# A change to a kernel

A Trainium2 kernel in Tile for eight cores. Each change is traced through the code before it is run; then its result is given, and at the end why.

## The inputs

From the reference program:

~~~python
kernel_name = 'mk_conv_seq_d2_conv_nchw192_914bc8'
~~~

The reference program's inputs, by name, type and shape, before any split over the cores:

~~~text
x: bfloat16 [8, 192, 64, 64]
L0_conv_ln_w: bfloat16 [192]
L0_conv_ln_b: bfloat16 [192]
L0_conv_in_proj_w: bfloat16 [384, 192]
L0_conv_conv_w: bfloat16 [192, 1, 3, 3]
L0_conv_conv_b: bfloat16 [192]
L0_conv_x_proj_w: bfloat16 [4, 20, 192]
L0_conv_dt_proj_w: bfloat16 [4, 192, 12]
L0_conv_dt_proj_b: bfloat16 [4, 192]
L0_conv_A_log: bfloat16 [4, 192, 4]
L0_conv_Ds: bfloat16 [4, 192]
L0_conv_out_norm_w: bfloat16 [192]
L0_conv_out_norm_b: bfloat16 [192]
L0_conv_out_proj_w: bfloat16 [192, 192]
L1_conv_g_w: bfloat16 [96, 192]
L1_conv_g_b: bfloat16 [96]
L1_conv_theta_w: bfloat16 [96, 192]
L1_conv_theta_b: bfloat16 [96]
L1_conv_phi_w: bfloat16 [96, 192]
L1_conv_phi_b: bfloat16 [96]
L1_conv_W_w: bfloat16 [192, 96]
L1_conv_W_b: bfloat16 [192]
~~~

## The kernel

This version passes the check below. Parts that the changes do not touch are left out, as marked.

~~~python
from contextlib import ExitStack
import ml_dtypes
import numpy as np
from concourse import mybir
from concourse.kernels.custom_comms.mesh import tile_mesh_allgather_device
BF = mybir.dt.bfloat16
F32 = mybir.dt.float32
I32 = mybir.dt.int32
AF = mybir.ActivationFunctionType
OP = mybir.AluOpType
AX = mybir.AxisListType
ET = mybir.EngineType
SLOTS = [0, 2, 1, 3]
# ... lines 14 to 16 left out
def _consts():
    c = {}
    c["ident"] = np.eye(128)
    c["ones"] = np.ones((128, 256)) / 192.0
    rep = np.zeros((128, 4, 128))
    for s in range(4):
        for n in range(4):
            for d in range(32):
                rep[32 * s + d, s, 32 * n + d] = 1
    c["rep"] = rep.reshape(128, 512)
    ssum = np.zeros((128, 32))
    for n in range(4):
        for d in range(32):
            ssum[32 * n + d, d] = 1
    c["ssum"] = ssum
    selbc = np.zeros((128, 4, 128))
    for i, (k, r) in enumerate(((0, 12), (0, 16), (2, 12), (2, 16))):
# ... lines 34 to 39 stand in the diff
    c["blk"] = blk
    ua = np.zeros((128, 4, 64))
    for j in range(4):
        for s in range(2):
            for d in range(32):
                ua[32 * j + d, j, 32 * s + d] = 1
    c["ua"] = ua.reshape(128, 256)
    ub = np.zeros((128, 2, 2, 64))
    for h in range(2):
        for j in range(2):
            for s in range(2):
                for d in range(32):
                    ub[64 * h + 32 * j + d, h, j, 32 * s + d] = 1
    c["ub"] = ub.reshape(128, 256)
    return c
def kernel(tc, ins, outs):
    nc = tc.nc
    out = outs[0]
    bf = ml_dtypes.bfloat16
    W = {
        k[3:].replace("conv_", "", 1): v[tuple(slice(None) for _ in v.shape)] for k, v in ins.items() if k != "x"
    }
    xv = ins["x"].rearrange("b c h w -> (b c) (h w)")
    ov = out.rearrange("b c h w -> b c (h w)")
# ... lines 64 to 73 stand in the diff
    C = {}
    o = 0
    for k in cs_:
        C[k] = ctile[:, o : o + cs_[k].shape[1]]
        o += cs_[k].shape[1]
    ident = C["ident"]
    ones = C["ones"].rearrange("p (s m) -> p s m", s=2)
    rep = C["rep"].rearrange("p (k m) -> p k m", k=4)
    selbc = C["selbc"].rearrange("p (k m) -> p k m", k=4)
    ua = C["ua"].rearrange("p (k m) -> p k m", k=4)
    ub = C["ub"].rearrange("p (h j m) -> p h j m", h=2, j=2)
    uA = P.tile([128, 4096], BF, name="uA")
    uB = P.tile([128, 2048], BF, name="uB")
    xdbl = P.tile([128, 4096], BF, name="xdbl")
    zdram = nc.dram_tensor("zscratch", [6, 128, 1024], BF)
    wx = P.tile([128, 2, 128], BF, name="wx")
# ... lines 90 to 93 left out
    wdt = P.tile([128, 6, 4, 32], BF, name="wdt")
    V1 = P.tile([128, 56], F32, name="V1")
    Aneg = P.tile([128, 24], F32, name="Aneg")
    VA = P.tile([128, 2, 8], F32, name="VA")
# ... lines 98 to 107 left out
    dselA = P.tile([128, 128], BF, name="dselA")
    dselB = P.tile([128, 2, 64], BF, name="dselB")
    def full_mm(os_, w, cs, rAs, rB, hs=(0, 1)):
        for o, rA in zip(os_, rAs):
            mm(o, w[:, 0, cs], rA, start=True, stop=False)
        for o, h in zip(os_, hs):
            hr = slice(64 * h, 64 * h + 64)
            mm(o, w[hr, 1, cs], rB[hr, :], start=False, stop=True)
    def halves(p):
        return [p[:, 0:512], p[:, 512:1024]]
    ysball = P.tile([128, 6144], BF, name="ysball")
    ysb = [ysball[:, 1024 * j : 1024 * j + 1024] for j in range(6)]
    xhA = [ysball[:, 2048 + 1024 * i : 3072 + 1024 * i].rearrange("p (h l) -> p h l", h=2) for i in range(4)]
# ... lines 121 to 127 stand in the diff
    QD = top.enter_context(tc.sbuf_pool(name="dt", bufs=2))
# ... lines 129 to 140 stand in the diff
            mm(p[:, 512 * e : 512 * e + 512], selbc[:, 2 * s + w, :], xd(s, 2 * c2 + e), start=True, stop=True)
        copy((Bs, Cs)[w][s][:, 1024 * c2 : 1024 * c2 + 1024], p[:])
    with tc.sbuf_pool(name="pre1", bufs=1) as Q1, tc.sbuf_pool(name="pre", bufs=2) as Q:
        xA, xB, warm = Bs[1], Cs[1][:, 0:2048], Cs[1][:, 2048:2560]
        diag = Cs[2][:, 0:2304].rearrange("p (a t m) -> p a t m", a=2, t=9)
        t_in = [Bs[3][:, 256 * m : 256 * m + 256] for m in range(3)]
        t_q = [Bs[3][:, 768 + 256 * m : 1024 + 256 * m] for m in range(3)]
        winr = Bs[3][:, 1536:2304].rearrange("p (s m) -> p s m", s=2)
        t_w = Bs[3][:, 2304:2496].rearrange("p (s m) -> p s m", s=2)
        t_or = Bs[3][:, 2496:2880].rearrange("p (s m) -> p s m", s=2)
        S3 = Bs[3][0:2, 2880:2976]
        wzrep = Cs[3][:, 0:1536].rearrange("p (s j q d) -> p s j q d", s=2, j=6, q=4)
        wo_t = [Cs[3][:, 1536 + 768 * a : 2304 + 768 * a].rearrange("p (j q d) -> p j q d", j=6, q=4) for a in range(2)]
        wdup = Cs[3][:, 3072:3328].rearrange("p (s m) -> p s m", s=2)
        wo_r = [t.rearrange("p (j c) -> p j c", j=6) for t in (Cs[3][:, 3328:4096], Bs[3][:, 2976:3744])]
# ... lines 156 to 159 left out
        nc.scalar.dma_start(out=ctile[:, 0:384], in_=nc.inline_tensor(call[:, 0:384].copy(), name="cst")[:, :])
        cst = nc.inline_tensor(call[:, 384:].copy(), name="cst2")
# ... lines 162 to 192 left out
        nc.gpsimd.memset(wdt[:], 0.0)
# ... lines 194 to 203 left out
        for r, nm in ((0, "out_norm_w"), (6, "out_norm_b")):
            nc.sync.dma_start(
                out=S1[r : r + 6, :].rearrange("j (q d) -> j q d", q=4),
                in_=W[nm].rearrange("(j d) -> j d", j=6).unsqueeze(1).to_broadcast([6, 4, 32]),
            )
        for s, k in enumerate(SLOTS):
# ... lines 210 to 221 left out
        def tr(o, i):
            n = i.shape[0]
            nc.tensor.transpose(o, i, ident[0:n, 0:n])
        def small():
            return PSY.tile([128, 512], F32, name="sm", tag="y")
        def put(t, rows, dst, col, dup=nc.vector.tensor_copy, evac=nc.vector.tensor_copy):
# ... lines 228 to 231 left out
            evac(
                dst[:, :, col : col + rows], pb[:, 0:256].rearrange("p (s m) -> p s m", s=2)[:, :, 0:rows]
            )
        allm = slice(0, 128)
        fill = []
        mub, cA, cB, sA, sB, rsd = {}, {}, {}, {}, {}, {}
        def M(i):
            p = big()
            full_mm(halves(p), ones, allm, [xAh[:, h, 512 * i : 512 * i + 512] for h in range(2)], xB[:, 512 * i : 512 * i + 512])
            mub[i] = Q.tile([128, 2, 512], BF, name="mub")
            nc.scalar.copy(mub[i][:].rearrange("p h c -> p (h c)"), p[:])
# ... lines 243 to 265 left out
        def I(i):
            pa = big()
            full_mm(halves(pa), win, slice(0, 128), [xhA[i][:, 0, :], xhA[i][:, 1, :]], xhB[i])
            nc.scalar.activation(
# ... lines 270 to 272 left out
                bias=ibias[:, 0:1],
# ... lines 274 to 289 left out
        def vecs(r):
# ... lines 291 to 295 left out
            nc.vector.tensor_copy(VA[:, :, 0:r], VAb[:, :, 0:r])
        def w_in(m, eng=nc.vector):
            if m < 2:
                put(t_in[m], 128, winr, 128 * m)
            else:
                put(t_in[m], 128, winr, 128 * m, nc.gpsimd.tensor_copy, nc.scalar.copy)
            ms = slice(128 * m, 128 * m + 128)
            for s in range(2):
                eng.tensor_scalar(win[:, s, ms], winr[:, s, ms], VA[:, s, 0:1], None, OP.mult)
        def b_in():
# ... lines 306 to 310 left out
            nc.vector.tensor_copy(
                t[:].rearrange("p s (r m) -> p s r m", r=2), winr[:, :, 128:192].unsqueeze(2).to_broadcast([128, 2, 2, 64])
# ... lines 313 to 317 left out
        def w_zrep():
            t = wzrep
            for s in range(2):
                nc.gpsimd.tensor_copy(
                    t[:, s], winr[:, s, 192:384].rearrange("p (j d) -> p j d", j=6).unsqueeze(2).to_broadcast([128, 6, 4, 32])
                )
        def b_z():
            t = wzrep
            p = small()
            for j in range(6):
                mm(p[:, j : j + 1], t[:, 0, j].rearrange("p q d -> p (q d)"), VAb[:, 0, 1:2], start=j == 0, stop=False, skip_group_check=True)
            for j in range(6):
                mm(p[:, j : j + 1], t[0:64, 1, j].rearrange("p q d -> p (q d)"), VAb[0:64, 1, 1:2], start=False, stop=j == 5, skip_group_check=True)
            nc.scalar.copy(zbias[:], p[:, 0:6])
        def taps(a):
            for t9 in range(9):
                nc.gpsimd.tensor_scalar(diag[:, a, t9, :], ident[:], cwf[:, a, t9 : t9 + 1], None, OP.mult)
        def w_x():
            put(t_x, 128, wx, 0, nc.gpsimd.tensor_copy, nc.scalar.copy)
        def w_dt():
# ... lines 338 to 340 left out
            for s, k in enumerate(SLOTS):
                rs = slice(32 * k, 32 * k + 32)
                nc.scalar.copy(wdt[rs, :, s, :], pb[rs, 0:192].rearrange("p (j d) -> p j d", j=6))
        def w_a():
# ... lines 345 to 349 left out
            nc.scalar.copy(V1[:], pb[:, 0:56])
            nc.scalar.activation(Aneg[:], V1[:, 32:56], AF.Exp)
            nc.vector.tensor_scalar(Aneg[:], Aneg[:], -1.0, -1.0e36, OP.mult, OP.max)
        def w_vec():
            pb = small()[:].bitcast(BF)
            tr(pb[0:96, 0:2], S3)
            nc.scalar.copy(V3b[:], pb[0:96, 0:2])
# ... lines 357 to 360 left out
            nc.scalar.copy(wwT[0:96, :], pb[0:96, 0:192])
        def w_q(m):
            put(t_q[m], 96, (wth, wph, wg)[m], 0, nc.gpsimd.tensor_copy, nc.scalar.copy)
        def w_rb():
            for a in range(2):
# ... lines 366 to 371 left out
                nc.scalar.activation(rbias[:, a : a + 1], p[:, 0:1], AF.Identity, bias=VA[:, a, 3:4])
        def w_d():
            nc.vector.reduce_sum(dsum[:], VA[:, :, 4:8], axis=AX.X)
            nc.gpsimd.tensor_scalar(dselA[:], ident[:], dsum[:, 0:1], None, OP.mult)
            nc.gpsimd.tensor_scalar(dselB[:].rearrange("p h c -> p (h c)"), ident[:], dsum[:, 1:2], None, OP.mult)
        def w_copies():
            for a, rows in ((0, 128), (1, 64)):
                nc.gpsimd.tensor_copy(
                    wo_t[a][0:rows],
                    t_or[0:rows, a, :].rearrange("c (j d) -> c j d", j=6).unsqueeze(2).to_broadcast([rows, 6, 4, 32]),
                )
        def w_out(a):
# ... lines 384 to 386 left out
                tr(pb[:, 128 * j : 128 * j + rows], wo_t[a][0:rows, j, :, :].rearrange("c q d -> c (q d)"))
            wo_s = wo_r[a][:, :, 0:rows]
            nc.scalar.copy(wo_s, pb[:, 0:768].rearrange("p (j c) -> p j c", j=6)[:, :, 0:rows])
            for dst, v0 in ((wow, 0), (wob, 6)):
                nc.gpsimd.tensor_tensor(
                    dst[:, :, 128 * a : 128 * a + rows],
                    wo_s,
# ... lines 394 to 399 stand in the diff
            for e in es:
                c = 2 * c2 + e
                for t9 in range(9):
                    dy, dx = divmod(t9, 3)
                    mm(
                        p[:, 512 * e : 512 * e + 512],
                        diag[:, a, t9, :],
                        pad[:, 8 * c + dy : 8 * c + dy + 8, dx : dx + 64],
                        start=t9 == 0,
                        stop=t9 == 8,
                    )
# ... lines 411 to 417 stand in the diff
            for t9 in range(9):
                dy, dx = divmod(t9, 3)
                w, v = cwf[:, a, t9 : t9 + 1], pad[:, r0 + dy : r0 + dy + nr, dx : dx + 64]
                if t9 == 0:
                    eng.tensor_scalar(acc[:], v, w, None, OP.mult)
                else:
# ... lines 424 to 448 stand in the diff
        nc.vector.tensor_copy(warm[0:1, 0:1], p[0:1, 0:1])
        vecs(2)
        M(0)
        w_in(0)
        S(0)
        M(1)
        w_in(1)
# ... lines 456 to 486 left out
        fill += [lambda: w_in(2, nc.gpsimd), w_vec, lambda: (w_zrep(), w_q(0)), lambda: w_q(1), lambda: w_q(2)]
        fill += [lambda: w_out(0), lambda: w_out(1), w_rb, b_z]
        conv(1, 0)
        conv(0, 1)
        silu_ew(0, 40, 8, aA)
        xproj(0)
        conv(0, 2, (0,))
# ... lines 494 to 500 stand in the diff
        conv(0, 3, (0,))
        silu_ew(0, 56, 8, aA2)
        xproj(2)
        xproj(3)
        col_order(2)
        col_order(3)
    with tc.sbuf_pool(name="scan", bufs=2) as Q:
        dts, dtus = {}, {}
        units = []
        for j in range(6):
            for s in range(4):
# ... lines 512 to 526 stand in the diff
            cs = slice(192 + 32 * j, 224 + 32 * j)
            for half in range(2):
                for c in range(2):
                    for q in range(4):
                        i, h = 2 * (q % 2) + c, q // 2
                        o = p[32 * q : 32 * q + 32, 512 * c : 512 * c + 512]
                        hr = slice(64 * h, 64 * h + 64)
                        if half == 0:
# ... lines 535 to 541 stand in the diff
            if c2 == 0:
# ... lines 543 to 629 stand in the diff
            if s == 0 and n == 0:
# ... lines 631 to 670 stand in the diff
                    if j == 5 and c == 1:
                        nc.vector.tensor_copy(o, yp[c][:])
                    else:
                        nc.scalar.copy(o, yp[c][:])
        extra = {u: [] for u in range(-4, NU + 2)}
        for k in range(3):
            extra[9 + 4 * k] += [lambda k=k: (zgate(2 * k), zgate(2 * k + 1))]
        for j in range(1, 6):
            b0 = 8 * (j - 1)
# ... lines 680 to 690 stand in the diff
        th = Bs[3][0:97, :].rearrange("p (i h c) -> p i h c", i=4, h=2)
        ph = uA[0:97, :].rearrange("p (i h c) -> p i h c", i=4, h=2)
        gT = xdbl[:, 0 : 32 * 97].rearrange("p (m o) -> p m o", o=97)
        def A1(h, i):
            return x1A[:, 2048 * h + 512 * i : 2048 * h + 512 * i + 512]
        def B1(i):
            return x1B[:, 512 * i : 512 * i + 512]
        yc = [Cs[0][:, 1024 * j : 1024 * j + 1024] for j in range(4)] + [Bs[1][:, 1024 * j : 1024 * j + 1024] for j in range(2)]
        sq = [Bs[1][:, 2048 + 1024 * j : 3072 + 1024 * j] for j in range(2)] + [
            Cs[1][:, 1024 * j : 1024 * j + 1024] for j in range(4)
        ]
        lv = Bs[2][:, 0:2048].bitcast(F32)
        rs_ = Bs[2][:, 2048:3072]
        mub = Bs[2][:, 3072:4096]
        st = {}
        mus, vars_, pas, pbs = {}, {}, {}, {}
        def reload():
            st["xA"], st["xB"] = dts[4], Bs[0][:, 2048:4096]
            st["zs"] = [dtus[4][:, 1024 * j : 1024 * j + 1024] for j in range(4)]
            st["zs"] += [Bs[0][:, 1024 * j : 1024 * j + 1024] for j in range(2)]
            for j in range(6):
                nc.sync.dma_start(out=st["zs"][j], in_=zdram[j])
            nc.sync.dma_start(out=st["xA"][:], in_=xv[0:128, :])
            for h in range(2):
                nc.sync.dma_start(out=st["xB"][64 * h : 64 * h + 64, :], in_=xv[128:192, 2048 * h : 2048 * h + 2048])
        def shift(i):
            zs = st["zs"]
            c = i % 2
            cs = slice(512 * c, 512 * c + 512)
            hq = [(h, slice(32 * (2 * h + i // 2), 32 * (2 * h + i // 2) + 32)) for h in range(2)]
            xa = st["xA"][:].rearrange("p (h l) -> p h l", h=2)[:, :, 512 * i : 512 * i + 512]
            xb = st["xB"][:, 512 * i : 512 * i + 512]
            p = big()
            for h, qs in hq:
                mm(p[:, 512 * h : 512 * h + 512], ident, xa[:, h, :], start=True, stop=False)
            for j in range(6):
                for h, qs in hq:
                    mm(p[:, 512 * h : 512 * h + 512], wob[qs, j, 0:128], zs[j][qs, cs], start=False, stop=j == 5)
            nc.scalar.copy(xa, p[:].rearrange("p (h l) -> p h l", h=2))
            p = big()
            for h, qs in hq:
                hs = slice(64 * h, 64 * h + 64)
                mm(p[hs, 512 * h : 512 * h + 512], ident[:, hs], xb, start=True, stop=False)
            for j in range(6):
                for h, qs in hq:
                    hs = slice(64 * h, 64 * h + 64)
                    mm(p[hs, 512 * h : 512 * h + 512], wob[qs, j, 128:192], zs[j][qs, cs], start=False, stop=j == 5)
            for h, qs in hq:
                hs = slice(64 * h, 64 * h + 64)
                nc.scalar.copy(xb[hs, :], p[hs, 512 * h : 512 * h + 512])
        def mean(js):
            if js[0] == 0:
                p = big()
                for c in range(2):
                    mus[c] = p[:, 512 * c : 512 * c + 512]
            for c in range(2):
                for j in js:
                    mm(mus[c], C["blk"], ysb[j][:, 512 * c : 512 * c + 512], start=j == 0, stop=j == 5)
            if js[-1] == 5:
                for c in range(2):
                    nc.scalar.copy(mub[:, 512 * c : 512 * c + 512], mus[c])
        def cut(c):
            return slice(512 * c, 512 * c + 512)
        def center(c, act):
            cs = cut(c)
            for j in range(6):
                nc.vector.tensor_tensor(yc[j][:, cs], ysb[j][:, cs], mub[:, cs], OP.subtract)
                if j in act:
                    nc.scalar.activation(sq[j][:, cs], yc[j][:, cs], AF.Square)
                else:
                    nc.vector.tensor_tensor(sq[j][:, cs], yc[j][:, cs], yc[j][:, cs], OP.mult)
        def gate(c, gp):
            for j in range(6):
                eng = nc.gpsimd if j in gp else nc.vector
                eng.tensor_tensor(ysb[j][:, cut(c)], yc[j][:, cut(c)], st["zs"][j][:, cut(c)], OP.mult)
        def var(c):
            cs = cut(c)
            v = PSY.tile([128, 512], F32, name="var", tag="y")
            for j in range(6):
                mm(v[:], C["blk"], sq[j][:, cs], start=j == 0, stop=j == 5)
            nc.scalar.activation(lv[:, cs], v[:], AF.Ln, bias=eps[:])
            nc.scalar.activation(rs_[:, cs], lv[:, cs], AF.Exp, scale=-0.5)
        def scale(c):
            for j in JO:
                nc.vector.tensor_tensor(ysb[j][:, cut(c)], ysb[j][:, cut(c)], rs_[:, cut(c)], OP.mult)
        def tiles(c):
            for i in (c, c + 2):
                for h in range(2):
                    q = 2 * h + i // 2
                    yield i, h, slice(32 * q, 32 * q + 32)
        def startA(c):
            for i in (c, c + 2):
                pas[i] = big()
                for h in range(2):
                    xa = st["xA"][:, 2048 * h + 512 * i : 2048 * h + 512 * i + 512]
                    mm(pas[i][:, 512 * h : 512 * h + 512], ident, xa, start=True, stop=False)
        def startB(c):
            p = big()
            for n, i in enumerate((c, c + 2)):
                pbs[i] = p[:, 512 * n : 512 * n + 512]
                for h in range(2):
                    hs = slice(64 * h, 64 * h + 64)
                    xb = st["xB"][:, 512 * i : 512 * i + 512]
                    mm(pbs[i][hs, :], ident[:, hs], xb, start=True, stop=False, skip_group_check=True)
        def projA(c, w, src, stop):
            for j in JO:
                for i, h, qs in tiles(c):
                    o = pas[i][:, 512 * h : 512 * h + 512]
                    mm(o, w[qs, j, 0:128], src[j][qs, cut(c)], start=False, stop=stop and j == 2)
        def projB(c, w, src, stop):
            for j in JO:
                for i, h, qs in tiles(c):
                    o = pbs[i][64 * h : 64 * h + 64, :]
                    mm(o, w[qs, j, 128:192], src[j][qs, cut(c)], start=False, stop=stop and j == 2, skip_group_check=True)
        JO = (3, 4, 5, 0, 1, 2)
        def residA(c):
            for n, i in enumerate((c, c + 2)):
                o, p = x1Ah[:, :, 512 * i : 512 * i + 512], pas[i][:].rearrange("p (h l) -> p h l", h=2)
                if n == 0:
                    nc.scalar.copy(o, p)
                else:
                    nc.vector.tensor_copy(o, p)
        def residB(c):
            nc.vector.tensor_copy(B1(c), pbs[c])
            nc.scalar.copy(B1(c + 2), pbs[c + 2])
        def heads(i):
            p, p2 = big(), big()
# ... lines 818 to 821 left out
            for w, pp in ((wth, p), (wph, p2)):
                for h in range(2):
                    hr = slice(64 * h, 64 * h + 64)
                    mm(pp[0:96, 512 * h : 512 * h + 512], w[hr, 1, :], B1(i)[hr, :], start=False, stop=True)
            nc.vector.tensor_scalar(th[0:96, i, :, :].rearrange("p h c -> p (h c)"), p[0:96, :], V3[:, 0:1], None, OP.add)
            nc.scalar.copy(ph[0:96, i, :, :].rearrange("p h c -> p (h c)"), p2[0:96, :])
            g = [PSY.tile([128, 512], F32, name="g", tag="y") for h in range(2)]
            for part in range(2):
                for m in range(4):
                    ms = slice(128 * m, 128 * m + 128)
                    for h in range(2):
                        hr = slice(64 * h, 64 * h + 64)
                        o = g[h][:, 96 * m : 96 * m + 96]
                        if part == 0:
                            mm(o, a[h][:, ms], wg[:, 0, :], start=m == 0, stop=False, skip_group_check=True)
                        else:
                            mm(o, B1(i)[hr, ms], wg[hr, 1, :], start=False, stop=m == 3, skip_group_check=True)
            for h in range(2):
                t0 = 8 * i + 4 * h
                o, p = gT[:, t0 : t0 + 4, 0:96], g[h][:, 0:384].rearrange("p (m o) -> p m o", m=4)
                if h:
                    nc.scalar.copy(o, p)
                else:
                    nc.vector.tensor_copy(o, p)
        extra[41] += [reload, lambda: nc.gpsimd.memset(gT[:, :, 96:97], 1.0)]
# ... lines 847 to 890 stand in the diff
        center(0, range(6))
        var(0)
        center(1, (3, 4, 5))
        gate(0, (0, 1, 2))
        startB(0)
        projB(0, wob, st["zs"], False)
        scale(0)
# ... lines 898 to 901 left out
        scale(1)
# ... lines 903 to 913 left out
    with tc.sbuf_pool(name="att2", bufs=2) as Q, tc.sbuf_pool(name="att3", bufs=1) as Q1:
        thf, phf = Bs[3][0:97, :], uA[0:97, :]
# ... lines 916 to 920 left out
        CH = [(256 * c, (0, 1)) for c in range(6)] + [(256 * c, (h,)) for c in (6, 7) for h in range(2)]
        def scores(c, b, kk):
            c0, hs = CH[c]
            w = 256 * len(hs)
            nk = 1024 // w
            p = big()
            for e in range(nk):
                m = key(b * nk + e)
                mm(
                    p[:, w * e : w * e + w],
                    phf[0:kk, 128 * m : 128 * m + 128],
                    th[0:kk, c0 // 512, hs[0] : hs[-1] + 1, c0 % 512 : c0 % 512 + 256],
# ... lines 933 to 935 left out
            e_ = Q.tile([128, 1024], BF, name="e", bufs=4)
            nc.scalar.activation(e_[:], p[:], AF.Exp)
            return e_
        def values(yq, c, b, e_):
            ns = 2 * len(CH[c][1])
            nk, w = 8 // ns, 128 * ns
            for e in range(nk):
                n = b * nk + e
                for s in range(ns):
                    mm(
# ... lines 946 to 950 left out
                        skip_group_check=True,
                    )
        def norm(c, yq):
            c0, hs = CH[c]
            ns = 2 * len(hs)
            yv = yq[:].rearrange("p (s o) -> p s o", s=4)[:, 0:ns, :]
            sm = sums[:, c0 // 64 + 2 * hs[0] :][:, 0:ns]
            nc.vector.tensor_copy(sm.unsqueeze(2), yv[:, :, 96:97])
            rc = Q.tile([128, 4], F32, name="rc")
            nc.vector.reciprocal(rc[:, 0:ns], sm)
            yn = Q.tile([128, 4, 96], BF, name="yn")
            nc.vector.tensor_tensor(
                yn[:, 0:ns, :], yv[:, :, 0:96], rc[:, 0:ns].unsqueeze(2).to_broadcast([128, ns, 96]), OP.mult
            )
            return yn
        def flip(c, yq, yn):
            ns = 2 * len(CH[c][1])
            yb = yq[:].bitcast(BF)
            for s in range(ns):
                nc.tensor.transpose(yb[0:96, 128 * s : 128 * s + 128], yn[:, s, :], ident[:])
            yt = Q.tile([96, 512], BF, name="yt")
            nc.vector.tensor_copy(yt[:, 0 : 128 * ns], yb[0:96, 0 : 128 * ns])
            return yt
        def outA(c, o, yt, mine):
            c0, hs = CH[c]
            w = 256 * len(hs)
            mm(o[:, 0:w], wwT[0:96, 0:128], yt[:, 0:w], start=True, stop=True)
            nc.vector.scalar_tensor_tensor(
# ... lines 979 to 981 left out
                x1Ah[:, hs[0] : hs[-1] + 1, c0 : c0 + 256],
                OP.add,
                OP.add,
            )
        def outB(c, o, yt, mine):
            c0, hs = CH[c]
# ... lines 988 to 990 left out
            rs = slice(64 * hs[0], 64 * hs[-1] + 64)
            nc.vector.scalar_tensor_tensor(
                mine[rs, w : w + 256], o[rs, 0:256], rbias[rs, 1:2], x1B[rs, c0 : c0 + 256], OP.add, OP.add
# ... lines 994 to 996 left out
        def send(c, mine, flagged):
            c0, hs = CH[c]
# ... lines 999 to 1009 left out
            for n, h in enumerate(hs):
                l0 = 2048 * h + c0
# ... lines 1012 to 1019 left out
        def attend(kk, check):
            LAG = 2
            steps = [(c, b) for c, (c0, hs) in enumerate(CH) for b in range(8 * len(hs))]
            es, yqs, st = {}, {}, {}
            todo = {}
            with tc.manual_schedule(engines={ET.PE, ET.Activation}):
                for t in range(len(steps) + LAG + 16):
# ... lines 1027 to 1031 left out
                    if 0 <= v < len(steps):
# ... lines 1033 to 1036 left out
                        if b == 8 * len(CH[c][1]) - 1:
                            late = c >= len(CH) - 2
                            def s1(c=c):
                                st[c] = {"yn": norm(c, yqs[c]), "mine": Q.tile([128, 770], BF, name="mine")}
                            def s2(c=c):
# ... lines 1042 to 1086 left out
~~~

## The check

Each version is built for the chip and then run in the instruction-level simulator with its race detector on. The run must end, and the outputs must be finite and agree with the reference within bounds. A version can fail by a data race, a semaphore race, a deadlock, NaN or inf, wrong values, a read of memory that it has not written, or a refusal by the build. The simulator fills memory that was never written with NaN and refuses most reads of bytes that still belong to an earlier tile. Tile gives a tile its slot at its first write; tiles of one tag take their slots in the order in which the code first writes them, while other ready work may be reordered; a deadlock over slots is found when the kernel is built. The race detector takes semaphore waits and drains, with what follows from them, as order. Queue order serves between TensorE's matmuls and transposes, except in the row-tile case below; on another engine it does not order a compute instruction's write after an earlier compute instruction's read, whatever the distance. It also counts as data races, when nothing orders them, two engines on one PSUM bank and 32-partition quadrant, reads included; two matmuls from different row tiles of one tiling mode into one bank and quadrant; and two Pool instructions in which different Q7 cores both read or both write the same 16 partitions, the cores being counted from each operand's start partition. A wait on an engine's compute instruction covers its earlier compute instructions. Most reads of SBUF or PSUM bytes last written under another tensor's name are refused, padding included.

## Change 1, to the kernel above

~~~diff
--- before.py
+++ after.py
@@ -34,6 +34,11 @@
         for n in range(4):
             selbc[32 * k + r + n, i, 32 * n : 32 * n + 32] = 1
     c["selbc"] = selbc.reshape(128, 512)
+    selcb = np.zeros((128, 128))
+    for i in range(4):
+        for n in range(4):
+            selcb[4 * i + n, 32 * i : 32 * i + 32] = 1
+    c["selcb"] = selcb
     blk = np.zeros((128, 128))
     for q in range(4):
         blk[32 * q : 32 * q + 32, 32 * q : 32 * q + 32] = 1 / 192.0
@@ -64,10 +69,13 @@
     mm = nc.tensor.matmul
     top = ExitStack()
     P = top.enter_context(tc.sbuf_pool(name="pers", bufs=1))
-    PS = top.enter_context(tc.psum_pool(name="psb", bufs=3))
+    PS = top.enter_context(tc.psum_pool(name="psb", bufs=2))
+    PB = top.enter_context(tc.psum_pool(name="pbp", bufs=1))
     PSY = top.enter_context(tc.psum_pool(name="psy", bufs=2))
+    turn = {"n": 0, "of": 3}
     def big():
-        return PS.tile([128, 1024], F32, name="big")
+        turn["n"] += 1
+        return (PB if turn["n"] % turn["of"] == 2 else PS).tile([128, 1024], F32, name="big", tag="big")
     cs_ = _consts()
     call = np.concatenate([cs_[k] for k in cs_], axis=1).astype(bf)
     ctile = P.tile([128, call.shape[1]], BF, name="consts")
@@ -121,7 +129,7 @@
     xhB_ = P.tile([128, 2048], BF, name="xhB")
     xhB = [xhB_[:, 512 * i : 512 * i + 512] for i in range(4)]
     win = P.tile([128, 2, 384], BF, name="win")
-    xdram = nc.dram_tensor("xscratch", [4, 8, 4096], BF)
+    xdram = nc.dram_tensor("xscratch", [2, 4, 4, 4096], BF)
     QB = top.enter_context(tc.sbuf_pool(name="bc", bufs=1))
     Bs = [QB.tile([128, 4096], BF, name=f"B{s}") for s in range(4)]
     Cs = [QB.tile([128, 4096], BF, name=f"C{s}") for s in range(4)]
@@ -129,12 +137,17 @@
     top_manual = ExitStack()
     top_manual.enter_context(tc.manual_schedule(engines={ET.PE, ET.Activation, ET.DVE, ET.Pool, ET.SP}))
     xdV = Bs[2]
-    uAV = uA[:].rearrange("p (h w) -> p w h", h=64)
-    uBV = uB[:].rearrange("p (h w) -> p w h", h=32)
-    def order(flat, vert, s, c):
-        return flat[:, 512 * c : 512 * c + 512] if s < 2 else vert[:, 8 * c : 8 * c + 8, :]
+    def rowv(t):
+        return t.rearrange("p (a h w) -> p h w a", a=2, w=32)
+    def colv(t):
+        return t.rearrange("p (a h b w) -> p b w a h", a=2, b=2, w=32)
+    def order(t, s, c):
+        par, q = (c // 4) ^ (s % 2), c % 4
+        if s < 2:
+            return t[:, 2048 * par + 512 * q : 2048 * par + 512 * q + 512]
+        return colv(t)[:, par, 8 * q : 8 * q + 8]
     def xd(s, c):
-        return order(xdbl, xdbl[:].rearrange("p (h w) -> p w h", h=64), s, c)
+        return order(xdbl[:], s, c)
     def bc_pe(s, w, c2, copy):
         p = big()
         for e in range(2):
@@ -394,6 +407,13 @@
                     V1[:, v0 : v0 + 6].unsqueeze(2).to_broadcast([128, 6, rows]),
                     OP.mult,
                 )
+        def unrow(dst, r0, nr, v, a):
+            nc.scalar.activation(
+                dst[:].rearrange("p (a h w) -> p a h w", a=2, w=32)[:, :, r0 : r0 + nr, :],
+                v.rearrange("p r (w a) -> p a r w", a=2),
+                AF.Silu,
+                bias=VA[:, a, 2:3],
+            )
         def conv(a, c2, es=(0, 1)):
             pad, dst = ((padA, uA), (padB, uB))[a]
             p = big()
@@ -411,7 +431,7 @@
                 if fill:
                     fill.pop(0)()
             n = 512 * len(es)
-            nc.scalar.activation(dst[:, 1024 * c2 : 1024 * c2 + n], p[:, 0:n], AF.Silu, bias=VA[:, a, 2:3])
+            unrow(dst, 16 * c2, 8 * len(es), p[:, 0:n].rearrange("p (r w) -> p r w", w=64), a)
         def conv_ew(eng, a, r0, nr):
             pad = (padA, padB)[a]
             acc = Q1.tile([128, nr, 64], F32, name=f"acc{a}{r0}")
@@ -424,25 +444,26 @@
                     eng.scalar_tensor_tensor(acc[:], v, w, acc[:], OP.mult, OP.add)
             return acc
         def silu_ew(a, r0, nr, acc):
-            dst = (uA, uB)[a]
-            nc.scalar.activation(
-                dst[:, 64 * r0 : 64 * (r0 + nr)], acc[:].rearrange("p r c -> p (r c)"), AF.Silu, bias=VA[:, a, 2:3]
-            )
+            unrow((uA, uB)[a], r0, nr, acc[:], a)
         def xproj(c2):
             p = big()
-            cs = [slice(512 * c, 512 * c + 512) for c in (2 * c2, 2 * c2 + 1)]
             hr = slice(64 * (c2 // 2), 64 * (c2 // 2) + 64)
             for e in range(2):
-                mm(p[:, 512 * e : 512 * e + 512], wx[:, 0, :], uA[:, cs[e]], start=True, stop=False)
+                c0 = 2048 * e + 512 * c2
+                mm(p[:, 512 * e : 512 * e + 512], wx[:, 0, :], uA[:, c0 : c0 + 512], start=True, stop=False)
             for e in range(2):
-                c0 = 1024 * (c2 % 2) + 512 * e
+                c0 = 1024 * e + 512 * (c2 % 2)
                 mm(p[:, 512 * e : 512 * e + 512], wx[hr, 1, :], uB[hr, c0 : c0 + 512], start=False, stop=True)
-            nc.scalar.copy(xdbl[:, 1024 * c2 : 1024 * c2 + 1024], p[:])
+            nc.scalar.copy(
+                xdbl[:].rearrange("p (a l) -> p a l", a=2)[:, :, 512 * c2 : 512 * c2 + 512],
+                p[:].rearrange("p (a l) -> p a l", a=2),
+            )
         def col_order(c2):
-            nc.vector.tensor_copy(
-                xdV[:].rearrange("p (w h) -> p h w", h=64)[:, 16 * c2 : 16 * c2 + 16, :],
-                xdbl[:, 1024 * c2 : 1024 * c2 + 1024].rearrange("p (h w) -> p h w", w=64),
-            )
+            for b in range(2):
+                nc.vector.tensor_copy(
+                    xdV[:].rearrange("p (b w a h) -> p b w a h", b=2, a=2, h=32)[:, b, :, :, 8 * c2 : 8 * c2 + 8],
+                    colv(xdbl[:])[:, b, :, :, 8 * c2 : 8 * c2 + 8],
+                )
         p = big()
         for _ in range(7):
             mm(p[:, 0:512], warm[:, 0:128], warm, start=True, stop=True)
@@ -494,7 +515,7 @@
         silu_ew(1, 16, 16, aB)
         xproj(1)
         for w in range(2):
-            for c2 in range(2):
+            for c2 in (0, 2):
                 bc_pe(0, w, c2, nc.vector.tensor_copy)
         col_order(0)
         col_order(1)
@@ -512,15 +533,19 @@
                 for n, g in enumerate((1, 0) if s % 2 else (0, 1)):
                     units.append((j, s, g, n))
         NU = len(units)
-        def to_dram(ks):
-            for k in ks:
-                src = xdbl if k % 2 == 0 else xdV
-                nc.sync.dma_start(out=xdram[k], in_=src[32 * k + 12 : 32 * k + 20, :])
+        def to_dram(ss):
+            for s in ss:
+                k = SLOTS[s]
+                src = (xdbl if s < 2 else xdV)[32 * k + 12 : 32 * k + 20, :]
+                for f in range(2):
+                    a = f ^ (s % 2)
+                    nc.sync.dma_start(
+                        out=xdram[:, s, :, 2048 * f : 2048 * f + 2048], in_=src[:, 2048 * a : 2048 * a + 2048]
+                    )
         def bc(s, w):
             for n in range(4):
-                r = 4 * w + n
                 nc.sync.dma_start(
-                    out=(Bs, Cs)[w][s][32 * n : 32 * n + 32, :], in_=xdram[SLOTS[s], r : r + 1, :].to_broadcast([32, 4096])
+                    out=(Bs, Cs)[w][s][32 * n : 32 * n + 32, :], in_=xdram[w, s, n : n + 1, :].to_broadcast([32, 4096])
                 )
         def zgate(j):
             p = big()
@@ -535,7 +560,7 @@
                             mm(o, win[:, 0, cs], xhA[i][:, h, :], start=True, stop=False)
                         else:
                             mm(o, win[hr, 1, cs], xhB[i][hr, :], start=False, stop=True)
-            z = Q.tile([128, 1024], BF, name="z", bufs=2)
+            z = Q.tile([128, 1024], BF, name="z", bufs=1)
             nc.scalar.activation(z[:], p[:], AF.Silu, bias=zbias[:, j : j + 1])
             nc.sync.dma_start(out=zdram[j], in_=z[:])
         def soft(j, c2):
@@ -543,87 +568,138 @@
                 dts[j] = QD.tile([128, 4096], BF, name="dt")
             p = big()
             for e in range(2):
-                c = 2 * c2 + e
-                es = slice(512 * e, 512 * e + 512)
-                mm(p[0:64, es], wdt[:, j, 0:2, :].rearrange("p s d -> p (s d)"), xd(0, c), start=True, stop=True)
-                mm(p[64:128, es], wdt[:, j, 2:4, :].rearrange("p s d -> p (s d)"), xd(2, c), start=True, stop=True)
+                for s in range(4):
+                    o = p[32 * s : 32 * s + 32, 512 * e : 512 * e + 512]
+                    mm(o, wdt[:, j, s, :], xd(s, 2 * c2 + e), start=True, stop=True)
             nc.scalar.activation(
                 dts[j][:, 1024 * c2 : 1024 * c2 + 1024], p[:], AF.Softplus, bias=V1[:, 12 + j : 13 + j]
             )
+        def u_order(j, c2):
+            p = big()
+            for e in range(2):
+                c = 2 * c2 + e
+                q = c % 4
+                for s in range(4):
+                    o = p[32 * s : 32 * s + 32, 512 * e : 512 * e + 512]
+                    par = (c // 4) ^ (s % 2)
+                    if j < 4:
+                        mm(o, ua[:, j, 0:32], order(uA[:], s, c), start=True, stop=True)
+                    elif s < 2:
+                        c0 = 1024 * par + 512 * (q % 2)
+                        mm(o, ub[:, q // 2, j - 4, 0:32], uB[:, c0 : c0 + 512], start=True, stop=True)
+                    else:
+                        pv = o.rearrange("p (w a h) -> p w a h", a=2, h=32)
+                        for hh in range(2):
+                            mm(
+                                pv[:, :, :, 16 * hh : 16 * hh + 16],
+                                ub[:, hh, j - 4, 0:32],
+                                colv(uB[:])[:, par, 8 * q : 8 * q + 8],
+                                start=hh == 0,
+                                stop=hh == 1,
+                                skip_group_check=True,
+                            )
+            return p
         def u4(j, c2):
             if c2 == 0:
                 dtus[j] = QD.tile([128, 4096], BF, name="dtu")
-            p = big()
-            for e in range(2):
-                c = 2 * c2 + e
-                es = slice(512 * e, 512 * e + 512)
-                if j < 4:
-                    mm(p[0:64, es], ua[:, j, :], order(uA, uAV, 0, c), start=True, stop=True)
-                    mm(p[64:128, es], ua[:, j, :], order(uA, uAV, 2, c), start=True, stop=True)
-                else:
-                    mm(p[0:64, es], ub[:, c // 4, j - 4, :], uB[:, 512 * (c % 4) : 512 * (c % 4) + 512], start=True, stop=True)
-                    pv = p[64:128, es].rearrange("p (w h) -> p w h", w=8)
-                    for hh in range(2):
-                        mm(
-                            pv[:, :, 32 * hh : 32 * hh + 32],
-                            ub[:, hh, j - 4, :],
-                            uBV[:, 8 * c : 8 * c + 8, :],
-                            start=hh == 0,
-                            stop=hh == 1,
-                            skip_group_check=True,
-                        )
-            nc.scalar.copy(dtus[j][:, 1024 * c2 : 1024 * c2 + 1024], p[:])
+            nc.scalar.copy(dtus[j][:, 1024 * c2 : 1024 * c2 + 1024], u_order(j, c2)[:])
         def dtu0(c2):
             if c2 == 0:
                 dtus[0] = QD.tile([128, 4096], BF, name="dtu")
-            p = big()
-            for e in range(2):
-                c = 2 * c2 + e
-                es = slice(512 * e, 512 * e + 512)
-                mm(p[0:64, es], ua[:, 0, :], order(uA, uAV, 0, c), start=True, stop=True)
-                mm(p[64:128, es], ua[:, 0, :], order(uA, uAV, 2, c), start=True, stop=True)
             cs = slice(1024 * c2, 1024 * c2 + 1024)
-            nc.vector.tensor_tensor(dtus[0][:, cs], p[:], dts[0][:, cs], OP.mult)
+            nc.vector.tensor_tensor(dtus[0][:, cs], u_order(0, c2)[:], dts[0][:, cs], OP.mult)
         def dtu(j, c2):
             cs = slice(1024 * c2, 1024 * c2 + 1024)
             nc.vector.tensor_tensor(dtus[j][:, cs], dtus[j][:, cs], dts[j][:, cs], OP.mult)
-        bt, at, ht, hct, yps = {}, {}, {}, {}, {}
+        bt, dr, at, mt, bp, ht, cbd, yps = {}, {}, {}, {}, {}, {}, {}, {}
         def load(u):
             j, s, g, n = units[u]
-            bt[u] = Q.tile([128, 2048], BF, name="b", bufs=5)
-            src = dtus[j][32 * s : 32 * s + 32, 2048 * g : 2048 * g + 2048]
-            for m in range(4):
-                q = nc.gpsimd if u < 2 and m > 1 else nc.sync
-                q.dma_start(out=bt[u][32 * m : 32 * m + 32, :], in_=src)
+            bt[u] = Q.tile([128, 2, 1024], BF, name="b", bufs=5)
+            dr[u] = Q.tile([128, 2, 1024], BF, name="d", bufs=4)
+            for t, src in ((dr[u], dts[j]), (bt[u], dtus[j])):
+                src = src[32 * s : 32 * s + 32, :].rearrange("p (f l) -> p f l", f=2)[:, :, 1024 * g : 1024 * g + 1024]
+                for m in range(4):
+                    q = nc.gpsimd if u < 2 and m > 1 else nc.sync
+                    q.dma_start(out=t[32 * m : 32 * m + 32, :, :], in_=src)
+        def decay1(u):
+            j, s, g, n = units[u]
+            col = 6 * SLOTS[s] + j
+            nc.scalar.activation(dr[u][:], dr[u][:], AF.Exp, scale=Aneg[:, col : col + 1])
         def decay(u):
             j, s, g, n = units[u]
-            at[u] = Q.tile([128, 2048], F32, name="a", bufs=3)
+            col = 6 * SLOTS[s] + j
+            at[u] = Q.tile([128, 1024], F32, name="a", bufs=2)
+            p = big()
+            for f in range(2):
+                for e in range(2):
+                    l0 = 2048 * f + 1024 * g + 512 * e
+                    mm(p[:, 512 * e : 512 * e + 512], rep[:, s, :], dts[j][:, l0 : l0 + 512], start=f == 0, stop=f == 1)
+            nc.scalar.activation(at[u][:], p[:], AF.Exp, scale=Aneg[:, col : col + 1])
+        def half(t, g):
+            return t[:].rearrange("p (f l) -> p f l", f=2)[:, :, 1024 * g : 1024 * g + 1024]
+        def bmul(u, eng=nc.gpsimd):
+            j, s, g, n = units[u]
+            eng.tensor_tensor(bt[u][:], bt[u][:], half(Bs[s], g), OP.mult)
+        def carry(u):
+            mt[u] = Q.tile([128, 1024], BF, name="m", bufs=1)
+            nc.vector.tensor_tensor(mt[u][:], dr[u][:, 1, :], bt[u][:, 0, :], OP.mult)
+        def pairsum(u):
+            bp[u] = PB.tile([128, 1024], F32, name="bp", tag="big")
+            for r, st_, sp in ((bt[u][:, 1, :], True, False), (mt[u][:], False, True)):
+                for e in range(2):
+                    es = slice(512 * e, 512 * e + 512)
+                    mm(bp[u][:, es], ident, r[:, es], start=st_, stop=sp)
+        def scan(u):
+            j, s, g, n = units[u]
+            rev = s % 2 == 1
+            ht[u] = Q.tile([128, 1026], BF, name="h", bufs=2)
+            st = slice(None, None, -1) if rev else slice(None)
+            o, edge = (ht[u][:, 0:1024], ht[u][:, 1024:1025]) if rev else (ht[u][:, 2:1026], ht[u][:, 1:2])
+            if n == 0:
+                init = 0.0
+                nc.vector.memset(edge, 0.0)
+            else:
+                init = ht[u - 1][:, 0:1] if rev else ht[u - 1][:, 1025:1026]
+                nc.vector.tensor_copy(edge, init)
+            nc.vector.tensor_tensor_scan(o[:, st], at[u][:, st], bp[u][:, st], init, OP.mult, OP.add)
+        def cfold(u, eng):
+            j, s, g, n = units[u]
+            eng.tensor_tensor(dr[u][:, 0, :], dr[u][:, 0, :], half(Cs[s], g)[:, 0, :], OP.mult)
+        def cmul(u):
+            j, s, g, n = units[u]
+            h0, hp = (0, 1) if s % 2 == 1 else (2, 1)
+            nc.vector.tensor_tensor(bt[u][:, 1, :], ht[u][:, h0 : h0 + 1024], half(Cs[s], g)[:, 1, :], OP.mult)
+            nc.vector.tensor_tensor(bt[u][:, 0, :], ht[u][:, hp : hp + 1024], dr[u][:, 0, :], OP.mult)
+        CB = Q.tile([128, 2048], BF, name="CB", bufs=1)
+        cst_ = {}
+        def cb_load():
+            for w in range(2):
+                cst_[w] = (Q.tile([128, 2048], BF, name="cbd", bufs=1) if w else CB)[0:16, :]
+                nc.sync.dma_start(out=cst_[w], in_=xdram[w, :, :, 0:2048].rearrange("s n l -> (s n) l"))
+        def cb_make():
+            nc.vector.tensor_tensor(cst_[1], cst_[0], cst_[1], OP.mult)
             for c2 in range(2):
                 p = big()
                 for e in range(2):
-                    l0 = 2048 * g + 1024 * c2 + 512 * e
-                    mm(p[:, 512 * e : 512 * e + 512], rep[:, s, :], dts[j][:, l0 : l0 + 512], start=True, stop=True)
-                col = 6 * SLOTS[s] + j
-                nc.scalar.activation(
-                    at[u][:, 1024 * c2 : 1024 * c2 + 1024], p[:], AF.Exp, scale=Aneg[:, col : col + 1]
-                )
-        def bmul(u, eng=nc.gpsimd):
-            j, s, g, n = units[u]
-            eng.tensor_tensor(bt[u][:], bt[u][:], Bs[s][:, 2048 * g : 2048 * g + 2048], OP.mult)
-        def scan(u):
-            j, s, g, n = units[u]
-            rev = s % 2 == 1
-            ht[u] = Q.tile([128, 2048], BF, name="h", bufs=3)
-            st = slice(None, None, -1) if rev else slice(None)
-            if n == 0:
-                init = 0.0
-            else:
-                init = ht[u - 1][:, 0:1] if rev else ht[u - 1][:, 2047:2048]
-            nc.vector.tensor_tensor_scan(ht[u][:, st], at[u][:, st], bt[u][:, st], init, OP.mult, OP.add)
-        def cmul(u):
-            j, s, g, n = units[u]
-            eng = nc.gpsimd if u % 3 == 1 and u > 6 else nc.vector
-            eng.tensor_tensor(bt[u][:], ht[u][:], Cs[s][:, 2048 * g : 2048 * g + 2048], OP.mult)
+                    l0 = 1024 * c2 + 512 * e
+                    mm(p[:, 512 * e : 512 * e + 512], C["selcb"][0:16, :], cst_[1][:, l0 : l0 + 512], start=True, stop=True)
+                nc.scalar.copy(CB[:, 1024 * c2 : 1024 * c2 + 1024], p[:])
+        def cb_mul(j):
+            cbd[j] = Q.tile([128, 2048], BF, name="cbd", bufs=1)
+            nc.vector.tensor_tensor(cbd[j][:], CB[:], dtus[j][:, 0:2048], OP.mult)
+        def cb_sum(j, s):
+            w = ident[:, 32 * s : 32 * s + 32]
+            t = cbd[j][:]
+            for c in range(2):
+                for q in range(4):
+                    o = yps[j][c][32 * q : 32 * q + 32, :]
+                    r0 = 16 * q + 8 * c
+                    if s < 2:
+                        o, r = o.rearrange("p (l a) -> p a l", a=2)[:, s % 2, :], t[:, 32 * r0 : 32 * r0 + 256]
+                    else:
+                        o = o.rearrange("p (h a w) -> p a h w", a=2, w=64)[:, s % 2]
+                        r = t.rearrange("p (w h) -> p h w", h=32)[:, r0 // 2 : r0 // 2 + 4, :]
+                    mm(o, w, r, start=False, stop=False, skip_group_check=True)
         def ysum(u):
             j, s, g, n = units[u]
             hc = bt[u]
@@ -631,40 +707,45 @@
                 yps[j] = [PSY.tile([128, 512], F32, name=f"yp{c}", tag="y") for c in range(2)]
                 for c in range(2):
                     for q in range(4):
-                        l0 = 1024 * q + 512 * c
+                        r0 = 16 * q + 8 * c
                         if j < 4:
-                            w, r = dselA[:, 32 * j : 32 * j + 32], uA[:, l0 : l0 + 512]
+                            w, r = dselA[:, 32 * j : 32 * j + 32], rowv(uA[:])[:, r0 : r0 + 8]
                         else:
                             w = dselB[:, q // 2, 32 * (j - 4) : 32 * (j - 4) + 32]
-                            r = uB[:, l0 % 2048 : l0 % 2048 + 512]
+                            r = rowv(uB[:])[:, r0 % 32 : r0 % 32 + 8]
                         mm(yps[j][c][32 * q : 32 * q + 32, :], w, r, start=True, stop=False, skip_group_check=True)
             yp = yps[j]
             last = s == 3 and n == 1
+            hx = hc[:, ::-1, :] if s % 2 else hc[:]
             if s < 2:
+                hv = hx.rearrange("p a (h w) -> p h w a", w=32)
                 for c in range(2):
                     for qq in range(2):
                         q = 2 * g + qq
                         mm(
                             yp[c][32 * q : 32 * q + 32, :],
                             C["ssum"],
-                            hc[:, 1024 * qq + 512 * c : 1024 * qq + 512 * c + 512],
+                            hv[:, 16 * qq + 8 * c : 16 * qq + 8 * c + 8],
                             start=False,
                             stop=False,
                             skip_group_check=True,
                         )
             else:
-                hv = hc[:].rearrange("p (w h) -> p h w", w=32)
+                hv = hx.rearrange("p a (w h) -> p h a w", h=32)
                 for c in range(2):
                     for q in range(4):
-                        o = yp[c][32 * q : 32 * q + 32, :].rearrange("p (r w) -> p r w", r=8)
+                        o = yp[c][32 * q : 32 * q + 32, :].rearrange("p (h a w) -> p h a w", a=2, w=64)
                         mm(
-                            o[:, :, 32 * g : 32 * g + 32],
+                            o[:, :, :, 32 * g : 32 * g + 32],
                             C["ssum"],
-                            hv[:, 16 * q + 8 * c : 16 * q + 8 * c + 8, :],
+                            hv[:, 8 * q + 4 * c : 8 * q + 4 * c + 4],
                             start=False,
                             stop=last,
                             skip_group_check=True,
                         )
+            if s == 3 and n == 0:
+                for s2 in range(4):
+                    cb_sum(j, s2)
             if last:
                 for c in range(2):
                     o = ysb[j][:, 512 * c : 512 * c + 512]
@@ -680,11 +761,14 @@
             extra[b0 + 1] += [lambda j=j: (u4(j, 0), u4(j, 1))]
             extra[b0 + 2] += [lambda j=j: (u4(j, 2), u4(j, 3))]
             extra[b0 + 3] += [lambda j=j: [soft(j, c) for c in range(4)]]
-            extra[b0 + 5] += [lambda j=j: (dtu(j, 0), dtu(j, 1))]
-            extra[b0 + 6] += [lambda j=j: (dtu(j, 2), dtu(j, 3))]
-        extra[0] += [lambda: [bc_pe(0, 1, c2, ac) for c2 in (2, 3)]]
+            extra[b0 + 5] += [lambda j=j: (dtu(j, 0), dtu(j, 2))]
+            extra[b0 + 6] += [lambda j=j: (dtu(j, 1), dtu(j, 3))]
+            extra[8 * j] += [lambda j=j: cb_mul(j)]
+        extra[4] += [cb_make]
+        extra[5] += [lambda: cb_mul(0)]
+        extra[0] += [lambda: [bc_pe(0, 1, c2, ac) for c2 in (1, 3)]]
         extra[0] += [lambda: bc(2, 1)]
-        extra[1] += [lambda: bc(3, 0)]
+        extra[1] += [lambda: bc(3, 0), cb_load]
         extra[2] += [lambda: bc(3, 1)]
         x1A, x1B = Cs[2], uB
         x1Ah = x1A[:].rearrange("p (h l) -> p h l", h=2)
@@ -847,44 +931,62 @@
         extra[44] += [lambda: nc.scalar.preload_act_table_set("natural_log_exp_and_others")]
         late = {43: [1], 44: [3]}
         dv, ac = nc.vector.tensor_copy, nc.scalar.copy
-        for c2 in range(4):
+        turn["of"] = 99999
+        turn["n"] = 3
+        for c2 in (0, 2, 1, 3):
             soft(0, c2)
             dtu0(c2)
-            if c2 % 2 == 1:
-                load(c2 // 2)
-            if c2 == 1:
-                to_dram((2, 1, 3))
+            if c2 > 1:
+                load(c2 - 2)
+            if c2 == 2:
+                to_dram((2, 1, 3, 0))
         load(2)
         bc(1, 1)
         bc(2, 0)
+        decay1(0)
         decay(0)
         bmul(0, nc.vector)
-        bc_pe(0, 0, 2, ac)
+        carry(0)
+        pairsum(0)
+        cfold(0, nc.vector)
+        bc_pe(0, 0, 1, ac)
         bc_pe(0, 0, 3, ac)
-        decay(1)
-        for c2 in (2, 3, 0, 1):
+        decay1(1)
+        for c2 in (1, 3, 0, 2):
             bc_pe(1, 0, c2, ac)
         while fill:
             fill.pop(0)()
+        bmul(1, nc.vector)
         for u in range(NU):
+            if u >= 1:
+                ysum(u - 1)
             for f in extra[u]:
                 f()
             if u + 3 < NU:
                 load(u + 3)
+            if u + 1 < NU:
+                decay(u + 1)
             if u + 2 < NU:
-                decay(u + 2)
+                decay1(u + 2)
                 bmul(u + 2)
+            if u + 1 < NU:
+                gp = u % 2 == 1 and u > 4
+                if gp:
+                    cfold(u + 1, nc.gpsimd)
+                carry(u + 1)
             scan(u)
-            if u == 0:
-                bmul(1, nc.vector)
+            if u + 1 < NU:
+                pairsum(u + 1)
             cmul(u)
-            if u >= 1:
-                ysum(u - 1)
+            if u + 1 < NU and not gp:
+                cfold(u + 1, nc.vector)
             for i in late.get(u, ()):
                 shift(i)
             if u == 46:
                 mean(range(5))
         ysum(NU - 1)
+        turn["of"] = 3
+        turn["n"] = 0
         mean([5])
         startA(0)
         projA(0, wob, st["zs"], False)
~~~

### Trace

1. Hunks in order.
 - `selcb`: new 128-column constant before `blk`, 256 B per partition.
 - PSUM pools: `PS` 3→2, new `PB` with one buffer, and `big()` picks between them through `turn`.
 - `xdram` becomes [2,4,4,4096]; `rowv`, `colv`, `order` and `xd` change.
 - `unrow`, `xproj` and `col_order` now store by column or row parity.
 - `bc_pe` is called with c2 (0,2); `to_dram`, `bc` and `z` (bufs=1) change.
 - `soft` and `u_order` use 32-column matmuls.
 - `load` fills two tiles, and the scan runs on pairs: tiles d, a, m, bp, h, CB, cbd.
 - `ysum` gets new views plus `cb_sum`; the extras and main loop are reordered.

2. PSUM. `PS` is 2×4 KiB, `PB` is 4 KiB and `PSY` 2×2 KiB: 16 KiB, all eight banks. In the scan `turn["n"]=3, turn["of"]=99999`, so every `big()` lands in `PS` and `PB` is left to `bp`. Can `bp` stall? `pairsum(u + 1)` is written after `scan(u)`, the only reader of `bp[u]`, so one slot suffices. `mean(range(5))` at u=46 holds one `PS` slot; u=47 has no `decay` or `soft`, and `mean([5])` releases it. Then n=0: `startA(0)` takes PS and PB, and `startB(0)` takes PS. Later tail orders are in omitted lines.

3. Layout. Position in `uA` is (a, h, w) with column 2w+a. `unrow` reads `"p r (w a) -> p a r w"`, so `conv(1,0)` fills rows 0–15 of `uB` and `silu_ew(1,16,16)` rows 16–31. `xproj(c2)` reads 2048e+512c2, which is parity e, rows 16c2..16c2+15, and writes the same place in `xdbl`. `colv` splits rows as 2h+b, so `[:, par, 8*q : 8*q+8]` is 8·2·32=512 elements, in pair order col·32+h. `col_order(0)` copies h 0..7, rows 0–15, which `xproj(0)` has produced. `bc_pe` with c2=0 and 2 reads q=0,1 of both parities, rows 0–31, ready after `xproj(1)`. These agree.

4. `u_order` for j≥4, s≥2: does the second matmul accumulate on stale data? The first has `start=True`, clearing the bits of the bank in that 32-partition quadrant. The second covers other columns (16hh) and overwrites. The Trainium skill's PSUM page gives that rule. Both have K=128, so no different row tiles meet.

5. Pair algebra. `decay` accumulates dt of f=0 and f=1, giving a1·a0. `carry` is a1·b0, and `pairsum` adds b1 through `ident`. The scan therefore gives h1. `cmul` forms C1·h1 and h_prev·(a0·C0). The missing C0·b0 is Σn B0·C0·dtu0, supplied by `cb_make`, `cb_mul` and `cb_sum`, with `xdram[..., 0:2048]` being the f=0 half. In reverse, h occupies 0:1024 with its edge at 1024, and previous is index+1 (hp=1). Forward, h starts at 2, edge at 1, hp=1. `ht[u - 1][:, 0:1]` and `1025:1026` are the last values. `hc[:, ::-1, :]` returns f to parity for odd s. The algebra closes.

6. `cb_sum` output: for s<2, r0=16q+8c and 32·r0..+256 are eight rows of pairs, written at stride 2 offset s%2. For s≥2, four row pairs by 64 columns. It runs with s=3, n=0, before the last stop, and after D's `start=True`. It fits.

7. Prologue data. Order c2=0,2,1,3: `load(0)` after c2=2 reads dt and dtu at 0:1024 and 2048:3072, which c2=0,2 wrote. `load(1)` follows c2=3. `bmul(1)` reads `Bs[0]` c2 1,3, written by `bc_pe(0,0,1/3)`. `cfold(1)` at u=0 reads `Cs[0]` c2=1, written in `extra[0]` that same trip. `bmul(2)` takes g=1 of `Bs[1]`, written by the (1,3,0,2) loop.

8. Middle trip, j=1: extra[5] does `dtu(1,0)`, `dtu(1,2)`, and then `load(8)` with g=0. extra[6] does 1 and 3 before `load(9)` with g=1. Slots: d has 4, and `load(u+3)` reuses u-1, finished by `cmul(u-1)`. b has 5, reusing u-2, read by `ysum(u-2)` in trip u-1. `at` has 2: `decay(u+1)` follows `scan(u-1)`. m has 1: `carry(u+1)` follows `pairsum(u)`. cbd has 1: the staging tile ends at extra[4], `cb_mul(0)` is at 5, and `cb_sum(j)` runs in trip 8j+7, before `cb_mul(j+1)` at 8j+8. No cycle appears among PE, DVE and Activation.

9. Last trips: u=47 skips the u+1 work, and `gp` is guarded by `u + 1 < NU`. `reload` at 41 overwrites `Bs[0]`, last read by `bmul(41)` at u=39, and `dts[4]`, last read by `decay(39)` at u=38.

10. Legality. The scan takes one PSUM input (`bp`); `at` is in SBUF. Pool `cfold` touches only SBUF. `cb_make` operands all start at partition 0.

11. `to_dram`: the output is [2,4,2048], the input [8,2048]. Would the build refuse unequal ranks? Element counts match, and the SBUF side keeps its partitions in dim 0, as the Trainium skill's SBUF page requires. Matmuls here already pair a flat 512 output with an [8,64] operand, but no printed line pairs unlike ranks in a DMA. The Trainium skill does not say, so this stays a risk.

12. Space. The scan pool was 20480+24576+12288+4096=61440 B. It is now b 20480, d 16384, a 8192, m 2048, h 4104, CB 4096, cbd 4096, z 2048: 61448 before padding. With `selcb` that is 264 B more. The total cannot be formed, since persistent tiles are partly omitted; one z buffer was given back to hold the sum almost level.

13. Weighing: data flow, slots and algebra close on the printed lines. Remaining risks are the unlike DMA ranks, a few hundred bytes of SBUF, and the three-way rotation in omitted tail code. The riskiest new access is `pairsum` into the single `PB` slot, closed by `scan(u)` preceding `pairsum(u + 1)`. The forecast is a pass.

Verdict before the run: it passes the check (chance of passing: 66 in 100).

### Result

The version passed the check.

## Why change 1 passed

A near version failed with a data race:

~~~text
concourse.bass_interp.WorkerRaceCondition: Worker process crashed during simulation: 1 (exit code 1), 2 (exit code 1), 3 (exit code 1), 4 (exit code 1), 5 (exit code 1), 6 (exit code 1), 7 (exit code 1), 8 (exit code 1)
[cut]
~~~

From that version to this one:

~~~diff
--- before.py
+++ after.py
@@ -689,6 +689,6 @@
             nc.vector.tensor_tensor(cbd[j][:], CB[:], dtus[j][:, 0:2048], OP.mult)
         def cb_sum(j, s):
-            w = ident[32 * s : 32 * s + 32, 32 * s : 32 * s + 32]
-            t = cbd[j][32 * s : 32 * s + 32, :]
+            w = ident[:, 32 * s : 32 * s + 32]
+            t = cbd[j][:]
             for c in range(2):
                 for q in range(4):
~~~

The easiest place to break was the new `cb_sum`. For each q and c it writes the same 32 partitions of `yps[j][c]` four times, once per s, without an intervening wait. What keeps it right is `w = ident[:, 32 * s : 32 * s + 32]` with `t = cbd[j][:]`: both operands span all 128 rows, so every matmul uses the same full-height row tile. The zeros of `ident` still select only rows 32s to 32s+31, so the values are unchanged.

The near version sliced both operands to `32 * s : 32 * s + 32`. That makes four row tiles, starting at rows 0, 32, 64 and 96, all writing one PSUM bank and quadrant. Queue order between TensorE instructions does not serve across row tiles of one tiling mode that write one bank and quadrant. That rule is stated in the check, and the Trainium skill's PSUM page says software must keep such writes apart. The message, as far as it is printed, gives only `WorkerRaceCondition` and names no pair; but only these operands differ, and the other matmuls into `yps` span 128 rows, so the colliding pair is two `cb_sum` matmuls of different `s`.

On a chip. No chip run of this version is shown, and a pass in the simulator leaves that open.

The trace in hindsight. The forecast was right. The data flow in steps 3 and 5 to 9 carried it, and the recounted 61448 B, 264 B and the slot trips hold. The row-tile question was tested in step 4 for `u_order` only; step 6 checked the shapes of `cb_sum`, said "It fits", and did not ask it, though `ident[:, 32 * s : 32 * s + 32]` closes it. Step 13 chose `pairsum` as the riskiest access instead. The pass settles the open doubts for the build and simulator: the unlike DMA ranks of step 11, the space of step 12, and the tail rotation of step 2, which rested on left-out lines.

To carry over. When a change adds accumulating matmuls into one PSUM bank and 32-partition quadrant, check the start and number of contraction rows of each: slices at different row tiles of one tiling mode collide when nothing orders them, while a full 128-row operand with a selecting weight stays in one row tile.
